# A change to a kernel

A Trainium2 kernel in raw Bass. Each change is traced through the code before it is run; then its result is given, and at the end why.

## The inputs

The reference program's inputs, by name, type and shape:

~~~text
x: float32 [16, 128, 128]
cond_1024: float32 [16, 128]
L0_cond_Wx: float32 [128, 512]
L0_cond_Wh: float32 [128, 512]
L0_cond_b: float32 [512]
L0_attn_W_theta: float32 [32, 128]
L0_attn_W_phi: float32 [32, 128]
L0_attn_W_g: float32 [128, 128]
L0_cond2_Wx: float32 [128, 512]
L0_cond2_Wh: float32 [128, 512]
L0_cond2_b: float32 [512]
L0_ffn_W1: float32 [128, 512]
L0_ffn_b1: float32 [512]
L0_ffn_W2: float32 [512, 128]
L0_ffn_b2: float32 [128]
~~~

## The kernel

This version passes the check below. Parts that the changes do not touch are left out, as marked.

~~~python
import math
from contextlib import ExitStack
import concourse.bass as bass
from concourse import mybir
def build(nc, x, cond, l1_wx, l1_wh, l1_b, w_theta, w_phi, w_g,
          l2_wx, l2_wh, l2_b, f_w1, f_b1, f_w2, f_b2, out):
    f32 = mybir.dt.float32
    bf16 = mybir.dt.bfloat16
    f16 = mybir.dt.float16
    ALU = mybir.AluOpType
    ACT = mybir.ActivationFunctionType
    NB, T, D = x.shape
    H = D
    LAT = w_theta.shape[0]
    P = 128
    CH = P // NB
    NCH = T // CH
    ITER = NCH // 2
    STEPS = 2 * CH
    NJ = f_w1.shape[1] // P
    FILL1 = [0, 4, 1, 2, 1, 4, 2, 4]
    FILL2 = [2, 2, 1, 2, 2, 3, 2, 3]
    GI, GF, GO, GG = range(4)
    SEEDED = [GG, GI, GO]
    SC_OUT = 1.0 / math.sqrt(D)
    Z_UNIT = 2.0 ** 10
    W_LOW, W_HIGH = 2.0 ** 8, 2.0 ** 18
    i32 = mybir.dt.int32
    EXPONENT = 0x7F800000
    ctx = ExitStack()
    with ctx:
        def sb(name, shape, dt=f32):
            return ctx.enter_context(nc.sbuf_tensor(name, shape, dt))
        def ps(name):
            return ctx.enter_context(nc.psum_tensor(name, [P, 512], f32))
        def sem(name):
            return ctx.enter_context(nc.semaphore(name))
        x_rows = sb("x_rows", [P, 2, D])
        xT = sb("xT", [P, NCH + 1, P])
        x2T = sb("x2T", [P, NCH + 1, P])
# ... lines 41 to 80 left out
        hist = sb("hist", [P, 2, P])
        hist_late = sb("hist_late", [P, NB, T - CH])
        rows = sb("rows", [P, 2, 2 * D])
        rows_t = sb("rows_t", [P, NB, 2 * D])
        rows0 = sb("rows0", [P, D])
        value_w = sb("value_w", [P, 4 * H])
        gate_rows = sb("gate_rows", [P, 4, H])
# ... lines 88 to 96 left out
        fbank = [ps("fbank0"), ps("fbank1")]
        gbank, ibank, cell = ps("gbank"), ps("ibank"), ps("cell")
        bankU, bankV, bankY = ps("bankU"), ps("bankV"), ps("bankY")
# ... lines 100 to 105 left out
        def shared_cols(p, g):
            if g == GO:
                return bankV[:, (2 + p) * P:(3 + p) * P]
            return (gbank if g == GG else ibank)[:, p * P:(p + 1) * P]
# ... lines 110 to 141 left out
        o_done = [sem("o_done1"), sem("o_done2")]
# ... lines 143 to 150 left out
        seeded = sem("seeded")
# ... lines 152 to 154 left out
        p_kept = sem("p_kept")
# ... lines 156 to 159 left out
        scores_ready = sem("scores_ready")
        scores_kept = sem("scores_kept")
# ... lines 162 to 166 left out
        gate_rows_ready = sem("gate_rows_ready")
        gate_rows_act = sem("gate_rows_act")
        gate_rows_dve = sem("gate_rows_dve")
        rows0_kept = sem("rows0_kept")
        early_attn_ready = sem("early_attn_ready")
        x2_first = sem("x2_first")
# ... lines 173 to 175 left out
        x2_projected = sem("x2_projected")
        hidden_ready = sem("hidden_ready")
# ... lines 178 to 183 left out
        def gate_cols(g):
            return slice(g * H, (g + 1) * H)
        x_ctb = x.rearrange("b (c t) d -> c t b d", t=CH)
        out_tb = out.rearrange("b (c t) d -> c t b d", t=CH)
        def h_unit(layer):
            return scale[layer][:, 0:1]
        def w_unit(layer):
            return scale[layer][:, 1:2]
        def h_back(layer):
            return scale[layer][:, 2:3]
        def pair_back(layer):
            return scale[layer][:, 3:4]
        def part(layer, which, g):
            return wh_parts[layer][:, which, gate_cols(g)]
        def rest_of_first(dve, g):
            dve.wait_ge(high_ready, {GG: 1, GI: 2, GO: 3}[g])
            nc.vector.scalar_tensor_tensor(out=part(0, 1, g), in0=wh[0][:, gate_cols(g)], scalar=w_unit(0),
                                           in1=part(0, 0, g), op0=ALU.mult, op1=ALU.subtract
                                           ).then_inc(parts_ready[0], 1)
        PARTS = [1 + 3, 3 + 2]
        SCALED = 10
        SET2 = 1 + 2 + 1
        def at(eng, value):
            return value if isinstance(value, int) else eng.snap(value)
# ... lines 208 to 215 left out
            def move_rows(c, slot):
                sp.wait_ge(rows_kept, c + 3)
                sp.dma_start(rows_t[c * CH:(c + 1) * CH, :, :], rows[:, slot, :]).then_inc(rows_moved[slot], 16)
# ... lines 219 to 231 left out
            def bring(i, half):
                c = i * 2 + half
                sp.wait_ge(y_ready, c)
                sp.dma_start(xres[:, half:half + 1, :], x2T[:, bass.ds(c, 1), :]).then_inc(xres_loaded[half], 16)
                sp.wait_ge(x2_projected, c)
                sp.dma_start(xin[:, 1 - half:2 - half, :], x2T[:, bass.ds(c + 1, 1), :]
                             ).then_inc(xin_loaded[1 - half], 16)
            def store(c, slot, count):
                sp.wait_ge(y_copied, count + 1)
                sp.dma_start(out_tb[c], y_sb[:, slot, :]).then_inc(y_stored[slot], 16)
# ... lines 242 to 280 left out
        UP_BANKS = [bankU, gbank, fbank[0], cell]
        @block.tensor
        def _(pe):
            def gate_out(p, g):
                return fbank[p][:, 0:P] if g == GF else shared_cols(p, g)
            def step_out(p, t, g):
                return gate_out(p, g)[:, NB * t:NB * t + NB]
            def bias_gate(layer, p, g, start=False):
                return nc.tensor.matmul(gate_out(p, g), bias[layer][:, gate_cols(g)], ones[:],
                                        start=start or g == GF, stop=False, skip_group_check=True)
            def project_gate(layer, p, g, tile):
                return nc.tensor.matmul(gate_out(p, g), wx[layer][:, gate_cols(g)], tile,
                                        start=False, stop=False, skip_group_check=True)
            warm_four = warm_w[:].unsqueeze(1).broadcast_to([P, 4, P])
            warm_three = warm_w[:].unsqueeze(1).broadcast_to([P, 3, P])
            def keep_warm(n):
                for k in range(n):
                    nc.tensor.matmul(fbank[k % 2][:, :], warm_w[:], warm_four, start=True, stop=True)
            def fill(p, n):
                for _ in range(n):
                    nc.tensor.matmul(fbank[1 - p][:, P:4 * P], warm_w[:], warm_three, start=False, stop=True,
                                     skip_group_check=True)
            def initial(layer, g):
                return nc.tensor.matmul(step_out(0, 0, g), wh[layer][:, gate_cols(g)], h0[:], start=False,
                                        stop=True, skip_group_check=True)
            def top_product(layer, out, made=2):
                pe.wait_ge(scale_made[layer], made)
                nc.tensor.matmul(out, ones[:], w_diag[:], start=True, stop=True).then_inc(top_ready[layer], 1)
            def step(layer, s, count, o_parts=None, after_seeds={}, x2_read=None, base_read=False):
                p, t = s // CH, s % CH
                def passes(h, g, parts):
                    if h is h_hi and 0 in parts and g in after_seeds:
                        pe.wait_ge(seeded, after_seeds[g])
                    for part in parts:
                        last = nc.tensor.matmul(step_out(p, t, g), wh_parts[layer][:, part, gate_cols(g)],
                                                h[:, (s - 1) % STEPS, :],
                                                start=False, stop=True, skip_group_check=True)
                    return last
                pe.wait_ge(h_ready[layer], count)
                nc.tensor.matmul(step_out(p, t, GF), whf[layer][:], ring[:, (s - 1) % STEPS, :],
                                 start=False, stop=True, skip_group_check=True).then_inc(f_ready[layer], 1)
                pe.wait_ge(hi_ready[layer], count)
                passes(h_hi, GG, (0, 1))
                passes(h_hi, GI, (0,))
                pe.wait_ge(lo_ready[layer], count)
                passes(h_lo, GG, (0, 1)).then_inc(g_ready[layer], 1)
                passes(h_hi, GI, (1,))
                passes(h_lo, GI, (0, 1)).then_inc(i_ready[layer], 1)
                if o_parts:
                    pe.wait_ge(parts_ready[layer], o_parts)
                if x2_read:
                    pe.wait_ge(x2_first, x2_read)
                if base_read:
                    pe.wait_ge(base_kept, 1)
                passes(h_hi, GO, (0, 1))
                passes(h_lo, GO, (0, 1)).then_inc(o_ready[layer], 1)
# ... lines 337 to 347 left out
            pe.wait_ge(cond_loaded, 16)
            nc.tensor.transpose(bankY[:, 0:NB], cond_rows[:], ident[0:NB, 0:NB]).then_inc(cond_transposed, 1)
            pe.wait_ge(bias1_loaded, 16)
            bias_gate(0, 0, GG, start=True)
# ... lines 352 to 357 left out
            pe.wait_ge(wh1_loaded, 16)
            initial(0, GG).then_inc(g_ready[0], 1)
            initial(0, GI).then_inc(i_ready[0], 1)
            bias_gate(0, 0, GO)
            initial(0, GO)
            project_gate(0, 0, GO, xT[:, 0, :]).then_inc(o_ready[0], 1)
            bias_gate(0, 0, GF)
            project_gate(0, 0, GF, xT[:, 0, :]).then_inc(f_ready[0], 1)
            def attention_weights():
                pe.wait_ge(attn_w_loaded, 48)
                nc.tensor.matmul(bankY[:, 0:P], wtp[:, 1, :], wtp[:, 0, :], start=True, stop=True)
                nc.tensor.matmul(bankY[:, 2 * P:3 * P], wtp[:, 0, :], wtp[:, 1, :], start=True, stop=True)
                nc.tensor.transpose(bankY[:, P:2 * P], wg_rows[:], ident[:])
                pe.wait_ge(batch_ready, 1)
                nc.tensor.matmul(bankY[:, 3 * P:4 * P], batch_of[:], batch_of[:], start=True, stop=True
                                 ).then_inc(proj_ready, 1)
            def row_products(half, bank):
                nc.tensor.matmul(bank[:, 0:2 * D], ring[:, CH * half:CH * half + CH, :].rearrange("p t b -> p (t b)"),
                                 proj[:].rearrange("p a n -> p (a n)"), start=True, stop=True).then_inc(rows_ready, 1)
            def score_products(c0, keys, q0, n):
                return nc.tensor.matmul(bankY[:, 2 * P + c0:2 * P + c0 + n], keys, queries[:, q0:q0 + n],
                                        start=True, stop=True)
            def early_attention(values, c0, q0, n):
                return nc.tensor.matmul(bankV[:, q0:q0 + n], values, scores[:, c0:c0 + n],
                                        start=False, stop=True, skip_group_check=True)
            def rhs(i, p):
                return xT[:, bass.ds(i * 2 + (p + 1), 1), :].rearrange("p c n -> p (c n)")
            def beside1(i, s, first=False, last=False):
                p, t = s // CH, s % CH
                if t == 0:
                    pe.wait_ge(rows_loaded[1 - p], i * 16 + 16 * (p + 1))
                    nc.tensor.transpose(bankU[:, 0:P], x_rows[:, 1 - p, :], ident[:]).then_inc(x_transposed, 1)
                no_history = first and p == 0
                if first and s == 1:
# ... lines 392 to 416 left out
                if t == 4 and not no_history:
                    pe.wait_ge(queries_kept, i * 2 + (p + 1))
                    pe.wait_ge(rows_kept, i * 2 + (p + 2))
                    score_products(0, ring[:, CH * (1 - p):CH * (2 - p), :].rearrange("p t b -> p (t b)"), 0, 2 * P
                                   ).then_inc(scores_ready, 1)
                if t == 2 and not last:
                    project_gate(0, 1 - p, GF, rhs(i, p))
                if first and s == 5:
                    pe.wait_ge(weights2_loaded, 96)
                    for k, g in enumerate(SEEDED):
                        nc.tensor.matmul(bankU[:, k * P:(k + 1) * P], bias[1][:, gate_cols(g)], ones[:],
                                         start=True, stop=True).then_inc(bias_spread, 1)
                elif no_history:
                    fill(0, (0, 0, 2, 2, 3, 0, 4, 3)[s])
                elif before_last and t == 1:
                    fill(p, 1)
                elif last and t >= 6:
                    fill(p, 1)
                else:
                    fill(p, FILL1[t])
                if last:
                    fill(p, {2: 1, 3: 1, 4: 1}.get(t, 0))
                    due = {3: (GG,), 5: (GI,), 6: (GO,)}
                elif no_history:
                    due = {3: (GG,), 4: (GI,), 5: (GO,)}
                else:
                    due = {3: (GG, GI), 4: (GO,)}
                for g in due.get(t, ()):
                    pe.wait_ge(seeded, t - 2 if no_history else i * 6 + (3 * p + 3))
                    pe.wait_ge(o_done[0], i * STEPS + (s + 1))
                    if last:
                        initial(1, g)
                    else:
                        project_gate(0, 1 - p, g, rhs(i, p))
                if first and s in (0, 2, 3):
                    pe.wait_ge(o_done[0], s + 1)
                    bias_gate(0, 1, SEEDED[max(s - 1, 0)]).then_inc(bias_spread, 1)
                if t == 6 and not no_history:
                    pe.wait_ge(scores_kept, i * 2 + (p + 1))
                    pe.wait_ge(o_done[0], i * STEPS + (s + 1))
                    attended = early_attention(rows[:, p, D:2 * D], 0, 0, 2 * P)
                    if last:
                        attended.then_inc(base_ready, 1)
                if last and t == 7:
                    project_gate(1, 0, GF, x2_base[:])
                    fill(p, 1)
                    pe.wait_ge(o_done[0], T)
                    project_gate(1, 0, GG, x2_base[:])
                    project_gate(1, 0, GI, x2_base[:])
            def seeds_before(c, t):
                return {1: {GG: c * 3 + 1, GI: c * 3 + 2}, 2: {GO: c * 3 + 3}}.get(t, {})
# ... lines 468 to 491 left out
            pe.wait_ge(h_ready[0], T)
            def rows_of(g, out):
                nc.tensor.matmul(out, last_keys, value_w[:, gate_cols(g)], start=True, stop=True
                                 ).then_inc(gate_rows_ready, 1)
            def attend_gate(g):
                return nc.tensor.matmul(gate_out(0, g), gate_rows[:, g, :], scores[:, 0:P], start=False, stop=True,
                                        skip_group_check=True)
            score_products(0, last_keys, 0, P).then_inc(scores_ready, 1)
            rows_of(GG, bankU[:, 0:P])
            rows_of(GI, fbank[1][:, 0:P])
            project_gate(1, 0, GO, x2_base[:])
            pe.wait_ge(scores_kept, NCH + 1)
            rows_of(GO, bankY[:, 0:P])
            pe.wait_ge(gate_rows_act, 1)
            attend_gate(GG).then_inc(g_ready[1], 1)
            rows_of(GF, bankU[:, 0:P])
            pe.wait_ge(gate_rows_dve, 1)
            attend_gate(GI).then_inc(i_ready[1], 1)
            pe.wait_ge(gate_rows_act, 2)
            attend_gate(GO).then_inc(o_ready[1], 1)
            bias_gate(1, 1, GF)
            pe.wait_ge(gate_rows_dve, 2)
            attend_gate(GF).then_inc(f_ready[1], 1)
            pe.sem_inc(x2_projected, 1)
            pe.wait_ge(parts_ready[1], PARTS[1])
            def outer_pair(q):
                if q >= 1:
                    pe.wait_ge(p_kept, q)
                for k in range(2):
                    last = nc.tensor.matmul(bankU[:, P * k:P * k + P],
                                            rows_t[:, 2 * q + k, 0:D], rows_t[:, 2 * q + k, D:2 * D],
                                            start=True, stop=True)
                last.then_inc(outer_ready, 1)
            LATE = T - STEPS
            def attend_pair(q):
                pe.wait_ge(p_kept, q + 1)
                if q >= 1:
                    pe.wait_ge(x2_done, q)
                for k in range(2):
                    last = nc.tensor.matmul(bankY[:, LATE * k:LATE * k + LATE],
                                            p_batch[:, 2 * q + k, :],
                                            hist_late[:, 2 * q + k, CH:], start=True, stop=True)
                last.then_inc(late_attn_ready, 1)
            def ffn_up(half, j, bank=bankU):
                return nc.tensor.matmul(bank[:, P * j:P * j + P],
                                        w1[:, j * P:j * P + P],
                                        ring[:, CH * half:CH * half + CH, :].rearrange("p t b -> p (t b)"),
                                        start=True, stop=True)
            def ffn_down(j):
                return nc.tensor.matmul(bankY[:, 0:D], relu[:, j, :], w2[:, j, :], start=False, stop=(j == NJ - 1))
            def residual(x2):
                return nc.tensor.matmul(bankY[:, 0:D], x2, ident[:], start=True, stop=False)
            for s in range(STEPS):
                if s > 0:
                    step(1, s, s, x2_read={2: 1, 4: 2}.get(s),
                         after_seeds={2: {GG: 3 * NCH + 1, GI: 3 * NCH + 2}, 3: {GO: 3 * NCH + 3},
                                      12: {GG: 3 * NCH + 4, GI: 3 * NCH + 5}, 13: {GO: 3 * NCH + 6}}.get(s, {}))
                if s == 0:
                    row_products(1, bankY)
                if s == 1:
                    nc.tensor.matmul(bankU[:, 0:D], hist[:, 0, :], proj[:, 1, :], start=True, stop=True
                                     ).then_inc(rows0_ready, 1)
                    fill(0, 2)
                    pe.wait_ge(rows_kept, NCH + 2)
                    pe.wait_ge(o_done[1], 2)
                    early_attention(rows[:, 0, D:2 * D], 0, 0, P).then_inc(early_attn_ready, 1)
                if s == 2:
                    score_products(0, last_keys, P, P)
                    score_products(P, hist[:, 0, :], P, P).then_inc(scores_ready, 1)
                    fill(0, 3)
                if s == 3:
                    pe.wait_ge(rows0_kept, 1)
                    pe.wait_ge(rows_moved[1], 16 * (ITER + 1))
                    pe.wait_ge(rows_moved[0], 16 * (ITER + 2))
                if 3 <= s < 3 + NB // 2:
                    outer_pair(s - 3)
                if s == 3:
                    pe.wait_ge(scores_kept, NCH + 2)
                    pe.wait_ge(o_done[1], 4)
                    early_attention(rows[:, 0, D:2 * D], 0, P, P)
                    early_attention(rows0[:], P, P, P).then_inc(early_attn_ready, 1)
                if s == 4:
                    pe.wait_ge(x2_first, 2)
                    project_gate(1, 1, GF, x2T[:, 1, :])
                if 5 <= s < 5 + NB // 2:
                    attend_pair(s - 5)
                if 4 <= s < 7:
                    pe.wait_ge(seeded, 3 * NCH + 3)
                    pe.wait_ge(o_done[1], s + 1)
                    last = project_gate(1, 1, SEEDED[s - 4], x2T[:, 1, :])
                    if s == 6:
                        last.then_inc(x2_projected, 1)
                if s in (11, 12):
                    if s == 11:
                        pe.wait_ge(p_kept, NB // 2)
                    for j in ((0, 1), (2, 3))[s - 11]:
                        last = ffn_up(0, j)
                    if s == 12:
                        last.then_inc(hidden_ready, 2)
                if s == 13:
                    pe.wait_ge(x2_done, NB // 2)
                    bias_gate(1, 0, GF)
                    fill(1, 2)
                    pe.wait_ge(seeded, 3 * NCH + 6)
                    pe.wait_ge(o_done[1], 14)
                    project_gate(1, 0, GG, x2T[:, 2, :])
                    project_gate(1, 0, GI, x2T[:, 2, :])
                if s == 14:
                    project_gate(1, 0, GF, x2T[:, 2, :])
                    residual(x2T[:, 0, :])
                    pe.wait_ge(relu_done, 4 + 2)
                    ffn_down(0)
                    ffn_down(1)
                if s == 15:
                    pe.wait_ge(relu_done, 4 + 4)
                    ffn_down(2)
                    ffn_down(3).then_inc(y_ready, 2)
                    fill(1, 2)
                    pe.wait_ge(o_done[1], 16)
                    project_gate(1, 0, GO, x2T[:, 2, :]).then_inc(x2_projected, 1)
            with pe.Fori(1, ITER) as i:
                for s in range(STEPS):
                    p, t = s // CH, s % CH
                    c = i * 2 + p
                    step(1, s, i * STEPS + s,
                         after_seeds={SEEDED[t - 1]: c * 3 + (3 * NCH + t)} if t in (1, 2, 3) else {})
                    if t == 0:
# ... lines 619 to 621 left out
                    if t == 1:
                        for j in range(2, 4):
                            last = ffn_up(1 - p, j)
                        last.then_inc(hidden_ready, 1)
                    if t == 2:
                        pe.wait_ge(xres_loaded[1 - p], i * 16 + 16)
# ... lines 628 to 648 left out
                    if t in (3, 6, 7):
                        pe.wait_ge(seeded, c * 3 + (3 * NCH + {3: 1, 6: 2, 7: 3}[t]))
                        pe.wait_ge(o_done[1], i * STEPS + (s + 1))
                        last = project_gate(1, 1 - p, {3: GG, 6: GI, 7: GO}[t], xin[:, 1 - p, :])
                        if t == 7:
                            last.then_inc(x2_projected, 1)
            pe.wait_ge(h_ready[1], T)
            for j in range(NJ):
                if j == NJ - 1:
                    pe.wait_ge(hi_ready[1], T)
                ffn_up(1, j, UP_BANKS[j]).then_inc(hidden_ready, 1)
            pe.wait_ge(xres_loaded[1], 16 * (ITER + 1))
            pe.wait_ge(y_copied, NCH + 1)
            residual(xres[:, 1, :])
            for j in range(NJ):
                if j % 2 == 0:
                    pe.wait_ge(relu_done, 4 * NCH + 1 + j // 2)
                else:
                    pe.wait_ge(relu_act_done, 1 + j // 2)
                last = ffn_down(j)
            last.then_inc(y_ready, 1)
        @block.scalar
        def _(act):
# ... lines 672 to 675 left out
            act.wait_ge(x_transposed, 1)
            nc.scalar.mul(xT[:, 0, :], bankU[:, 0:P], Z_UNIT).then_inc(xT_kept, 1)
            act.wait_ge(cond_transposed, 1)
            nc.scalar.mul(h0[:], bankY[:, 0:NB], Z_UNIT).then_inc(h0_kept, 1)
            def high_of_first(g):
                nc.scalar.mul(part(0, 0, g), wh[0][:, gate_cols(g)], w_unit(0)).then_inc(high_ready, 1)
            def keep_proj(k):
                if k == 0:
                    act.wait_ge(proj_ready, 1)
                    nc.scalar.mul(proj[:, 0, :], bankY[:, 0:P], pair_back(0))
                if k == 1:
                    nc.scalar.mul(proj[:, 1, :], bankY[:, P:2 * P], h_back(0))
                if k == 2:
                    nc.scalar.mul(proj_at[:], bankY[:, 2 * P:3 * P], pair_back(0)).then_inc(rows_kept, 1)
            def set_layer2(s):
                if s == 5:
# ... lines 692 to 700 left out
                if s == 14:
                    nc.scalar.mul(whf[1][:], wh[1][:, gate_cols(GF)], w_unit(1)).then_inc(parts_ready[1], 1)
                if s == 15:
                    nc.scalar.mul(w1[:], w1[:], h_back(1)).then_inc(set2_ready, 1)
            def step(layer, s, n, first=False, opening=False):
                p, t = s // CH, s % CH
                n1 = n + 1
                if opening:
                    act.sem_inc(f_done[layer], 1)
                else:
                    act.wait_ge(f_ready[layer], n1)
                    nc.scalar.activation(fgate[:], fbank[p][:, NB * t:NB * t + NB],
                                         ACT.Sigmoid, scale=1.0 / Z_UNIT).then_inc(f_done[layer], 1)
                if first:
                    act.wait_ge(scale_made[0], SCALED - 2)
                    high_of_first(GG)
                    high_of_first(GI)
                act.wait_ge(g_ready[layer], n1)
                nc.scalar.activation(g_slots, shared_cols(p, GG)[:, NB * t:NB * t + NB],
                                     ACT.Tanh, scale=1.0 / Z_UNIT).then_inc(scan_inputs[layer], 1)
                act.wait_ge(i_ready[layer], n1)
                nc.scalar.activation(i_slots, shared_cols(p, GI)[:, NB * t:NB * t + NB],
                                     ACT.Sigmoid, scale=1.0 / Z_UNIT).then_inc(scan_inputs[layer], 1)
                if first:
                    high_of_first(GO)
                act.wait_ge(o_ready[layer], n1)
                nc.scalar.activation(ogate[:], shared_cols(p, GO)[:, NB * t:NB * t + NB],
                                     ACT.Sigmoid, scale=1.0 / Z_UNIT).then_inc(o_done[layer], 1)
                act.wait_ge(c_ready[layer], n1)
                nc.scalar.activation(tanhc, c_psum, ACT.Tanh).then_inc(h_inputs[layer], 1)
            def keep_rows(slot, i, c, bank=bankY):
                act.wait_ge(rows_moved[slot], i * 16 + 16)
                act.wait_ge(rows_ready, c + 1)
                nc.scalar.copy(rows[:, slot, :], bank[:, 0:2 * D]).then_inc(rows_kept, 1)
            def keep_seeds(k):
                act.wait_ge(bias_spread, k + 1)
                nc.scalar.copy(seeds[0][:, k, :], shared_cols(1, SEEDED[k])).then_inc(seeded, 1)
            def seed(layer, p, kinds):
                for k in kinds:
                    nc.scalar.copy(shared_cols(1 - p, SEEDED[k]), seeds[layer][:, k, :]).then_inc(seeded, 1)
            def beside1(i, s, first=False, last=False):
                p, t = s // CH, s % CH
                if first and s == 6:
                    act.wait_ge(bias_spread, 6)
                    nc.scalar.copy(seeds[1][:].rearrange("p k n -> p (k n)"), bankU[:, 0:3 * P]
                                   ).then_inc(seeds2_kept, 1)
                if t < 2 and not (first and s < 2):
                    seed(int(last), p, ((0, 1), (2,))[t])
                if t == 1:
                    c = at(act, i * 2 + (p + 1))
                    act.wait_ge(x_transposed, i * 2 + (p + 2))
                    nc.scalar.mul(xT[:, bass.ds(c, 1), :].rearrange("p c n -> p (c n)"),
                                  bankU[:, 0:P], Z_UNIT).then_inc(xT_kept, 1)
                if first and s == 7:
                    nc.scalar.copy(same_batch[:].rearrange("p (c n) -> p c n", c=2),
                                   bankY[:, 3 * P:4 * P].unsqueeze(1).broadcast_to([P, 2, P])).then_inc(rows_kept, 1)
                if t == 2 and not (first and p == 0):
                    keep_rows(p, i, i * 2 + p)
                if first and s == 3:
                    act.sem_inc(queries_kept, 1)
                elif t == 3:
                    act.wait_ge(queries_ready, i * 2 + (p + 1))
                    nc.scalar.copy(queries[:], bankU[:, 0:2 * P]).then_inc(queries_kept, 1)
                if first and 2 <= s <= 4:
                    keep_seeds(s - 2)
# ... lines 766 to 773 left out
            with act.Fori(1, ITER - 1) as i:
                for s in range(STEPS):
                    step(0, s, i * STEPS + s)
                    beside1(i, s)
            for s in range(STEPS):
                step(0, s, (ITER - 1) * STEPS + s)
                beside1(ITER - 1, s, last=s >= CH)
            act.wait_ge(gate_rows_ready, 1)
            nc.scalar.copy(gate_rows[:, GG, :], bankU[:, 0:P]).then_inc(gate_rows_act, 1)
            act.wait_ge(gate_rows_ready, 3)
            nc.scalar.copy(gate_rows[:, GO, :], bankY[:, 0:P]).then_inc(gate_rows_act, 1)
            for s in range(STEPS):
                step(1, s, s, opening=s == 0)
                if s == 0:
                    keep_rows(0, ITER, NCH)
                seed(1, s // CH, {1: (0, 1), 2: (2,), 11: (0, 1), 12: (2,)}.get(s, ()))
                if s == 2:
                    act.wait_ge(rows0_ready, 1)
                    nc.scalar.copy(rows0[:], bankU[:, 0:D]).then_inc(rows0_kept, 1)
                if 3 <= s < 3 + NB // 2:
                    q = s - 3
                    act.wait_ge(outer_ready, q + 1)
                    nc.scalar.copy(p_batch[:, 2 * q:2 * q + 2, :].rearrange("p a n -> p (a n)"),
                                   bankU[:, 0:2 * D]).then_inc(p_kept, 1)
            with act.Fori(1, ITER) as i:
                for s in range(STEPS):
                    step(1, s, i * STEPS + s)
                    if s % CH < 3:
                        seed(1, s // CH, (s % CH,))
            for j in (1, 3):
                act.wait_ge(hidden_ready, NCH + 1 + j)
                nc.scalar.activation(relu[:, j, :], UP_BANKS[j][:, P * j:P * j + P], ACT.Relu,
                                     bias=b1[:, j:j + 1]).then_inc(relu_act_done, 1)
        @block.vector
        def _(dve):
# ... lines 809 to 811 left out
            nc.vector.memset(zeros[:], 0.0).then_inc(consts_ready, 1)
            nc.vector.memset(hist[:, 1, :], 0.0).then_inc(hist_cleared, 1)
            nc.vector.memset(units[:, 0:1], 0.5 * W_LOW * 2.0 ** 5).then_inc(units_set, 1)
            nc.vector.memset(units[:, 1:2], 0.5 * W_LOW * 2.0 ** -5).then_inc(units_set, 1)
# ... lines 816 to 820 left out
            def most_of(out, cols, layer, loaded):
                dve.wait_ge(loaded, 16)
                nc.vector.tensor_reduce(out, wh[layer][:, cols], axis=mybir.AxisListType.X, op=ALU.max,
                                        apply_absolute_value=True).then_inc(scale_made[layer], 1)
            def spread_most(layer, made):
                dve.wait_ge(scale_made[layer], made)
                nc.vector.tensor_scalar(w_diag[:], ident[:], w_most[layer][:], 1.0 / Z_UNIT, ALU.mult,
                                        ALU.mult).then_inc(scale_made[layer], 1)
            def top_of(layer, top):
                dve.wait_ge(top_ready[layer], 1)
                nc.vector.tensor_reduce(w_top[:], top, axis=mybir.AxisListType.X, op=ALU.max
                                        ).then_inc(scale_made[layer], 1)
            def power_of(layer, made):
                dve.wait_ge(scale_made[layer], made)
                nc.vector.tensor_tensor(out=w_pow[:].bitcast(i32), in0=w_top[:].bitcast(i32), in1=exponent[:],
                                        op=ALU.bitwise_and).then_inc(scale_made[layer], 1)
                dve.wait_ge(scale_made[layer], made + 1)
                nc.vector.tensor_scalar(w_pow[:], w_pow[:], W_LOW, W_HIGH, ALU.max, ALU.min
                                        ).then_inc(scale_made[layer], 1)
            def inverse_of(layer, made):
                dve.wait_ge(scale_made[layer], made)
                nc.vector.tensor_tensor(out=w_inv[:].bitcast(i32), in0=w_pow[:].bitcast(i32), in1=exponent[:],
                                        op=ALU.bitwise_xor).then_inc(scale_made[layer], 1)
            def units_of(layer, made):
                nc.vector.tensor_scalar(scale[layer][:, 0:1], w_pow[:], 2.0 ** 5 / W_LOW, None,
                                        ALU.mult).then_inc(scale_made[layer], 1)
                dve.wait_ge(scale_made[layer], made)
                nc.vector.tensor_scalar(scale[layer][:, 1:3], units[:], w_inv[:], None,
                                        ALU.mult).then_inc(scale_made[layer], 1)
            def fills_of(layer, made):
                dve.wait_ge(scale_made[layer], made)
                nc.vector.tensor_scalar(unit_fill[layer][:], ones[:, 0:NB], h_unit(layer), 1.0 / Z_UNIT,
                                        ALU.mult, ALU.mult).then_inc(scale_made[layer], 1)
                nc.vector.tensor_scalar(scale[layer][:, 3:4], h_back(layer), h_back(layer), SC_OUT,
                                        ALU.mult, ALU.mult).then_inc(scale_made[layer], 1)
# ... lines 856 to 865 left out
            rest_of_first(dve, GG)
            def step(layer, s, n, first=False, opening=False):
                n1 = n + 1
                if not opening:
                    dve.wait_ge(f_done[layer], n1)
                    nc.vector.tensor_tensor(out=fc_slots, in0=fgate[:], in1=c_psum,
                                            op=ALU.mult).then_inc(scan_inputs[layer], 1)
                dve.wait_ge(scan_inputs[layer], n * 3 + 3)
                nc.vector.tensor_tensor_scan(out=c_scan, data0=scan_mul, data1=scan_add, initial=0.0,
                                             op0=ALU.mult, op1=ALU.add).then_inc(c_ready[layer], 1)
                if first:
                    rest_of_first(dve, GI)
                dve.wait_ge(o_done[layer], n1)
                if first:
                    dve.wait_ge(scale_made[0], SCALED - 1)
                nc.vector.tensor_tensor(out=ogate_h[:], in0=ogate[:], in1=unit_fill[layer][:],
                                        op=ALU.mult).then_inc(h_inputs[layer], 1)
                dve.wait_ge(h_inputs[layer], n * 2 + 2)
                nc.vector.tensor_tensor(out=ring[:, s, :], in0=tanhc, in1=ogate_h[:],
                                        op=ALU.mult).then_inc(h_ready[layer], 1)
                nc.vector.tensor_tensor(out=h_hi[:, s, :], in0=tanhc, in1=ogate_h[:],
                                        op=ALU.mult).then_inc(hi_ready[layer], 1)
                dve.wait_ge(hi_ready[layer], n1)
                nc.vector.tensor_tensor(out=h_lo[:, s, :], in0=ring[:, s, :], in1=h_hi[:, s, :],
                                        op=ALU.subtract).then_inc(lo_ready[layer], 1)
                if first:
                    rest_of_first(dve, GO)
            def keep_scores(n):
                nc.vector.tensor_tensor(out=scores[:, 0:n], in0=bankY[:, 2 * P:2 * P + n], in1=same_batch[:, 0:n],
                                        op=ALU.mult).then_inc(scores_kept, 1)
            def early_x2(c):
                dve.wait_ge(early_attn_ready, c + 1)
                nc.vector.scalar_tensor_tensor(out=x2T[:, c, :], in0=xT[:, c, :], scalar=1.0 / Z_UNIT,
                                               in1=bankV[:, P * c:P * c + P], op0=ALU.mult, op1=ALU.add
                                               ).then_inc(x2_first, 1)
            def beside1(i, s):
                p, t = s // CH, s % CH
                if t == 5 and isinstance(i, int) and i == 0 and p == 0:
                    dve.sem_inc(scores_kept, 1)
                elif t == 5:
                    dve.wait_ge(scores_ready, i * 2 + (p + 1))
                    keep_scores(2 * P)
                first = isinstance(i, int) and i == 0
                if t == CH - 1 and first:
                    keep_first(p)
                if t == CH - 1 and p == 0 and not first:
                    keep_late(0, i * STEPS - CH)
                if s == 0 and not first:
                    keep_late(1, i * STEPS - STEPS)
            def keep_first(p):
                nc.vector.tensor_copy(hist[:, p, :].rearrange("p (t b) -> p t b", b=NB),
                                      ring[:, CH * p:CH * p + CH, :]).then_inc(hist_done, 1)
            def keep_late(p, at_col):
                nc.vector.tensor_copy(hist_late[:, :, bass.ds(at_col, CH)].rearrange("p b t -> p t b"),
                                      ring[:, CH * p:CH * p + CH, :]).then_inc(hist_done, 1)
            def rest_of_second(cols):
                dve.wait_ge(parts_ready[1], 2)
                nc.vector.tensor_tensor(out=wh_parts[1][:, 1, cols], in0=wh_rest[:, cols], in1=wh_parts[1][:, 0, cols],
                                        op=ALU.subtract).then_inc(parts_ready[1], 1)
# ... lines 925 to 952 left out
            for s in range(STEPS):
# ... lines 954 to 958 left out
                                            bankY[:, 2 * P:4 * P], h_back(0), None, ALU.mult
                                            ).then_inc(value_w_kept, 1)
                if s == STEPS - 2:
                    dve.wait_ge(base_ready, 1)
                    nc.vector.scalar_tensor_tensor(out=x2_base[:], in0=xT[:, 0, :], scalar=1.0 / Z_UNIT,
                                                   in1=bankV[:, 0:P], op0=ALU.mult, op1=ALU.add
                                                   ).then_inc(base_kept, 1)
            dve.wait_ge(scores_ready, NCH + 1)
            keep_scores(P)
            dve.wait_ge(gate_rows_ready, 2)
            nc.vector.tensor_copy(gate_rows[:, GI, :], fbank[1][:, 0:P]).then_inc(gate_rows_dve, 1)
            dve.wait_ge(lo_ready[0], T)
            nc.vector.memset(fc_slots, 0.0).then_inc(scan_inputs[1], 1)
            dve.wait_ge(scale_made[1], SCALED + 4)
            dve.wait_ge(gate_rows_ready, 4)
            nc.vector.tensor_copy(gate_rows[:, GF, :], bankU[:, 0:P]).then_inc(gate_rows_dve, 1)
            def late_x2(q):
                dve.wait_ge(late_attn_ready, q + 1)
                nc.vector.scalar_tensor_tensor(out=late(x2T)[:, 2 * q:2 * q + 2],
                                               in0=late(xT)[:, 2 * q:2 * q + 2], scalar=1.0 / Z_UNIT,
                                               in1=bankY[:, 0:2 * (T - STEPS)].rearrange(
                                                   "p (b c t) -> p b c t", b=2, t=CH),
                                               op0=ALU.mult, op1=ALU.add).then_inc(x2_done, 1)
            def late(tile):
                return tile[:, 2:NCH, :].rearrange("p c (t b) -> p b c t", b=NB)
            dve.sem_inc(y_copied, 2)
            dve.sem_inc(relu_done, 4)
            def relu_block(j, bank=bankU):
                nc.vector.tensor_scalar(relu[:, j, :], bank[:, P * j:P * j + P],
                                        b1[:, j:j + 1], 0.0, ALU.add, ALU.max).then_inc(relu_done, 1)
            for s in range(STEPS):
                step(1, s, s, opening=s == 0)
                if s == 0:
                    keep_late(1, T - STEPS)
                if s in (1, 3):
                    early_x2(s // 2)
                if s == 2:
                    dve.wait_ge(scores_ready, NCH + 2)
                    keep_scores(2 * P)
                if 5 <= s < 5 + NB // 2:
                    late_x2(s - 5)
                if s == 13:
                    dve.wait_ge(hidden_ready, 2)
                    relu_block(0)
                    relu_block(1)
                if s == 14:
                    relu_block(2)
                    relu_block(3)
# ... lines 1007 to 1011 left out
            with dve.Fori(1, ITER) as i:
                for s in range(STEPS):
# ... lines 1014 to 1016 left out
                    if t == 2:
                        dve.wait_ge(hidden_ready, c + 1)
                    if 2 <= t < 2 + NJ:
                        relu_block(t - 2)
# ... lines 1021 to 1026 left out
            for j in (0, 2):
                dve.wait_ge(hidden_ready, NCH + 1 + j)
                relu_block(j, UP_BANKS[j])
            dve.wait_ge(y_ready, NCH + 1)
            nc.vector.tensor_tensor(out=y_sb[:, 1, :], in0=bankY[:, 0:D], in1=b2[:], op=ALU.add).then_inc(y_copied, 1)
_INS = ['x', 'cond_1024', 'L0_cond_Wx', 'L0_cond_Wh', 'L0_cond_b', 'L0_attn_W_theta', 'L0_attn_W_phi', 'L0_attn_W_g',
        'L0_cond2_Wx', 'L0_cond2_Wh', 'L0_cond2_b', 'L0_ffn_W1', 'L0_ffn_b1', 'L0_ffn_W2', 'L0_ffn_b2']
def kernel(**inputs):
# ... lines 1035 to 1040 left out
    for name in _INS:
        a = _np.ascontiguousarray(inputs[name])
        arrays[f"in_{name}_dram"] = a
        args.append(nc.dram_tensor(f"in_{name}_dram", a.shape, _mybir.dt.from_np(a.dtype), kind="ExternalInput").ap())
    x = inputs['x']
    out = nc.dram_tensor("out_0_dram", tuple(x.shape), _mybir.dt.float32, kind="ExternalOutput").ap()
# ... lines 1047 to 1050 left out
~~~

## The check

Each version is built for the chip and then run in the instruction-level simulator with its race detector on. The run must end, and the outputs must be finite and agree with the reference within bounds. A version can fail by a data race, a semaphore race, a deadlock, NaN or inf, wrong values, a read of memory that it has not written, or a refusal by the build. The simulator fills memory that was never written with NaN and refuses most reads of bytes that still belong to an earlier tile. The race detector takes semaphore waits and drains, with what follows from them, as order. Queue order serves between TensorE's matmuls and transposes, except in the row-tile case below; on another engine it does not order a compute instruction's write after an earlier compute instruction's read, whatever the distance. It also counts as data races, when nothing orders them, two engines on one PSUM bank and 32-partition quadrant, reads included; two matmuls from different row tiles of one tiling mode into one bank and quadrant; and two Pool instructions in which different Q7 cores both read or both write the same 16 partitions, the cores being counted from each operand's start partition. A wait on an engine's compute instruction covers its earlier compute instructions. Most reads of SBUF or PSUM bytes last written under another tensor's name are refused, padding included.

## Change 1, to the kernel above

~~~diff
--- before.py
+++ after.py
@@ -430,13 +430,13 @@
                     fill(0, (0, 0, 2, 2, 3, 0, 4, 3)[s])
                 elif before_last and t == 1:
                     fill(p, 1)
-                elif last and t >= 6:
+                elif last and t == 6:
                     fill(p, 1)
                 else:
                     fill(p, FILL1[t])
                 if last:
                     fill(p, {2: 1, 3: 1, 4: 1}.get(t, 0))
-                    due = {3: (GG,), 5: (GI,), 6: (GO,)}
+                    due = {3: (GG,), 4: (GO,), 5: (GI,)} if last else {3: (GG,), 5: (GI,), 7: (GO,)}
                 elif no_history:
                     due = {3: (GG,), 4: (GI,), 5: (GO,)}
                 else:
@@ -499,18 +499,19 @@
             score_products(0, last_keys, 0, P).then_inc(scores_ready, 1)
             rows_of(GG, bankU[:, 0:P])
             rows_of(GI, fbank[1][:, 0:P])
+            rows_of(GF, fbank[1][:, P:2 * P])
             project_gate(1, 0, GO, x2_base[:])
             pe.wait_ge(scores_kept, NCH + 1)
             rows_of(GO, bankY[:, 0:P])
             pe.wait_ge(gate_rows_act, 1)
             attend_gate(GG).then_inc(g_ready[1], 1)
-            rows_of(GF, bankU[:, 0:P])
             pe.wait_ge(gate_rows_dve, 1)
             attend_gate(GI).then_inc(i_ready[1], 1)
             pe.wait_ge(gate_rows_act, 2)
             attend_gate(GO).then_inc(o_ready[1], 1)
+            row_products(1, bankY)
+            pe.wait_ge(gate_rows_dve, 2)
             bias_gate(1, 1, GF)
-            pe.wait_ge(gate_rows_dve, 2)
             attend_gate(GF).then_inc(f_ready[1], 1)
             pe.sem_inc(x2_projected, 1)
             pe.wait_ge(parts_ready[1], PARTS[1])
@@ -543,70 +544,68 @@
                 return nc.tensor.matmul(bankY[:, 0:D], x2, ident[:], start=True, stop=False)
             for s in range(STEPS):
                 if s > 0:
-                    step(1, s, s, x2_read={2: 1, 4: 2}.get(s),
-                         after_seeds={2: {GG: 3 * NCH + 1, GI: 3 * NCH + 2}, 3: {GO: 3 * NCH + 3},
+                    step(1, s, s, x2_read={3: 1, 4: 2}.get(s),
+                         after_seeds={1: {GO: 3 * NCH + 1}, 2: {GG: 3 * NCH + 2, GI: 3 * NCH + 3},
                                       12: {GG: 3 * NCH + 4, GI: 3 * NCH + 5}, 13: {GO: 3 * NCH + 6}}.get(s, {}))
                 if s == 0:
-                    row_products(1, bankY)
+                    fill(0, 1)
                 if s == 1:
                     nc.tensor.matmul(bankU[:, 0:D], hist[:, 0, :], proj[:, 1, :], start=True, stop=True
                                      ).then_inc(rows0_ready, 1)
-                    fill(0, 2)
                     pe.wait_ge(rows_kept, NCH + 2)
+                    score_products(0, last_keys, P, P)
+                    score_products(P, hist[:, 0, :], P, P).then_inc(scores_ready, 1)
                     pe.wait_ge(o_done[1], 2)
                     early_attention(rows[:, 0, D:2 * D], 0, 0, P).then_inc(early_attn_ready, 1)
                 if s == 2:
-                    score_products(0, last_keys, P, P)
-                    score_products(P, hist[:, 0, :], P, P).then_inc(scores_ready, 1)
-                    fill(0, 3)
+                    fill(0, 2)
+                    pe.wait_ge(rows0_kept, 1)
+                    pe.wait_ge(scores_kept, NCH + 2)
+                    pe.wait_ge(o_done[1], 3)
+                    early_attention(rows[:, 0, D:2 * D], 0, P, P)
+                    early_attention(rows0[:], P, P, P).then_inc(early_attn_ready, 1)
                 if s == 3:
-                    pe.wait_ge(rows0_kept, 1)
+                    pe.wait_ge(x2_first, 1)
+                    project_gate(1, 1, GF, x2T[:, 1, :])
+                    fill(0, 1)
+                    pe.wait_ge(seeded, 3 * NCH + 3)
+                    pe.wait_ge(o_done[1], 4)
+                    project_gate(1, 1, GG, x2T[:, 1, :])
+                    project_gate(1, 1, GI, x2T[:, 1, :])
+                if s == 4:
                     pe.wait_ge(rows_moved[1], 16 * (ITER + 1))
                     pe.wait_ge(rows_moved[0], 16 * (ITER + 2))
-                if 3 <= s < 3 + NB // 2:
-                    outer_pair(s - 3)
-                if s == 3:
-                    pe.wait_ge(scores_kept, NCH + 2)
-                    pe.wait_ge(o_done[1], 4)
-                    early_attention(rows[:, 0, D:2 * D], 0, P, P)
-                    early_attention(rows0[:], P, P, P).then_inc(early_attn_ready, 1)
-                if s == 4:
-                    pe.wait_ge(x2_first, 2)
-                    project_gate(1, 1, GF, x2T[:, 1, :])
+                if s == 12:
+                    pe.wait_ge(p_kept, NB // 2)
+                    ffn_up(0, 0)
+                    ffn_up(0, 1)
+                if 4 <= s < 4 + NB // 2:
+                    outer_pair(s - 4)
                 if 5 <= s < 5 + NB // 2:
                     attend_pair(s - 5)
-                if 4 <= s < 7:
-                    pe.wait_ge(seeded, 3 * NCH + 3)
-                    pe.wait_ge(o_done[1], s + 1)
-                    last = project_gate(1, 1, SEEDED[s - 4], x2T[:, 1, :])
-                    if s == 6:
-                        last.then_inc(x2_projected, 1)
-                if s in (11, 12):
-                    if s == 11:
-                        pe.wait_ge(p_kept, NB // 2)
-                    for j in ((0, 1), (2, 3))[s - 11]:
-                        last = ffn_up(0, j)
-                    if s == 12:
-                        last.then_inc(hidden_ready, 2)
+                if s == 4:
+                    pe.wait_ge(o_done[1], 5)
+                    project_gate(1, 1, GO, x2T[:, 1, :]).then_inc(x2_projected, 1)
                 if s == 13:
+                    ffn_up(0, 2)
+                    ffn_up(0, 3).then_inc(hidden_ready, 2)
+                    bias_gate(1, 0, GF)
                     pe.wait_ge(x2_done, NB // 2)
-                    bias_gate(1, 0, GF)
-                    fill(1, 2)
                     pe.wait_ge(seeded, 3 * NCH + 6)
                     pe.wait_ge(o_done[1], 14)
                     project_gate(1, 0, GG, x2T[:, 2, :])
-                    project_gate(1, 0, GI, x2T[:, 2, :])
                 if s == 14:
-                    project_gate(1, 0, GF, x2T[:, 2, :])
                     residual(x2T[:, 0, :])
                     pe.wait_ge(relu_done, 4 + 2)
                     ffn_down(0)
                     ffn_down(1)
+                    pe.wait_ge(o_done[1], 15)
+                    project_gate(1, 0, GI, x2T[:, 2, :])
                 if s == 15:
                     pe.wait_ge(relu_done, 4 + 4)
                     ffn_down(2)
                     ffn_down(3).then_inc(y_ready, 2)
-                    fill(1, 2)
+                    project_gate(1, 0, GF, x2T[:, 2, :])
                     pe.wait_ge(o_done[1], 16)
                     project_gate(1, 0, GO, x2T[:, 2, :]).then_inc(x2_projected, 1)
             with pe.Fori(1, ITER) as i:
@@ -780,18 +779,19 @@
                 beside1(ITER - 1, s, last=s >= CH)
             act.wait_ge(gate_rows_ready, 1)
             nc.scalar.copy(gate_rows[:, GG, :], bankU[:, 0:P]).then_inc(gate_rows_act, 1)
-            act.wait_ge(gate_rows_ready, 3)
+            act.wait_ge(gate_rows_ready, 4)
             nc.scalar.copy(gate_rows[:, GO, :], bankY[:, 0:P]).then_inc(gate_rows_act, 1)
             for s in range(STEPS):
                 step(1, s, s, opening=s == 0)
                 if s == 0:
+                    seed(1, 0, (2,))
                     keep_rows(0, ITER, NCH)
-                seed(1, s // CH, {1: (0, 1), 2: (2,), 11: (0, 1), 12: (2,)}.get(s, ()))
-                if s == 2:
+                seed(1, s // CH, {1: (0, 1), 11: (0, 1), 12: (2,)}.get(s, ()))
+                if s == 1:
                     act.wait_ge(rows0_ready, 1)
                     nc.scalar.copy(rows0[:], bankU[:, 0:D]).then_inc(rows0_kept, 1)
-                if 3 <= s < 3 + NB // 2:
-                    q = s - 3
+                if 4 <= s < 4 + NB // 2:
+                    q = s - 4
                     act.wait_ge(outer_ready, q + 1)
                     nc.scalar.copy(p_batch[:, 2 * q:2 * q + 2, :].rearrange("p a n -> p (a n)"),
                                    bankU[:, 0:2 * D]).then_inc(p_kept, 1)
@@ -965,13 +965,12 @@
                                                    ).then_inc(base_kept, 1)
             dve.wait_ge(scores_ready, NCH + 1)
             keep_scores(P)
-            dve.wait_ge(gate_rows_ready, 2)
+            dve.wait_ge(gate_rows_ready, 3)
             nc.vector.tensor_copy(gate_rows[:, GI, :], fbank[1][:, 0:P]).then_inc(gate_rows_dve, 1)
+            nc.vector.tensor_copy(gate_rows[:, GF, :], fbank[1][:, P:2 * P]).then_inc(gate_rows_dve, 1)
             dve.wait_ge(lo_ready[0], T)
             nc.vector.memset(fc_slots, 0.0).then_inc(scan_inputs[1], 1)
             dve.wait_ge(scale_made[1], SCALED + 4)
-            dve.wait_ge(gate_rows_ready, 4)
-            nc.vector.tensor_copy(gate_rows[:, GF, :], bankU[:, 0:P]).then_inc(gate_rows_dve, 1)
             def late_x2(q):
                 dve.wait_ge(late_attn_ready, q + 1)
                 nc.vector.scalar_tensor_tensor(out=late(x2T)[:, 2 * q:2 * q + 2],
@@ -990,11 +989,14 @@
                 step(1, s, s, opening=s == 0)
                 if s == 0:
                     keep_late(1, T - STEPS)
-                if s in (1, 3):
-                    early_x2(s // 2)
+                if s == 1:
+                    dve.wait_ge(scores_ready, NCH + 2)
+                    dve.wait_ge(early_attn_ready, 1)
+                    keep_scores(2 * P)
                 if s == 2:
-                    dve.wait_ge(scores_ready, NCH + 2)
-                    keep_scores(2 * P)
+                    early_x2(1)
+                if s == 3:
+                    early_x2(0)
                 if 5 <= s < 5 + NB // 2:
                     late_x2(s - 5)
                 if s == 13:
~~~

### Trace

1. The hunks, in order.
- PE `beside1`: the filler at `last`, t=7 goes from 1 to `FILL1[7]` = 4. In `due`, GO's `initial(1, GO)` moves from t=6 to t=4 (bankV).
- PE between layers: `rows_of(GF)` moves to `fbank[1][:, P:2P]`. `row_products(1, bankY)` moves ahead of layer 2. `wait gate_rows_dve 2` goes before `bias_gate(1, 1, GF)`.
- PE opening 16 steps of layer 2: score products at s=1, early attention at s=1 and 2, x2 projections at s=3 and 4, outer pairs from s=4, `ffn_up` at s=12 and 13, later projections at s=13 to 15 (bankU, bankV, bankY, gbank, ibank, fbank).
- ACT: GO gate rows wait for 4; GO seed at s=0; `rows0` at s=1; `p_batch` copies from s=4.
- DVE: both gate rows come from fbank[1] after count 3. `keep_scores(2P)` at s=1, `early_x2(1)` at s=2, `early_x2(0)` at s=3.

2. Sizes: the eight-entry `FILL1`, indexed by t, gives CH=8, NB=16, STEPS=16, NB//2=8. All PSUM names existed before. In the `last` half p=1, so `fill(1, 4)` writes `fbank[0][:, P:4P]`, while the F gate uses 0:P and has `start=False`. No printed reader takes the filler columns of fbank[0].

3. Is `initial(1, GO)` at t=4 early? The loop waits `seeded >= i*6+6`, which is 3*NCH at i=ITER-1, and ACT seeds only at t<2. It also waits `o_done[0] >= i*STEPS + s + 1`, so ACT's bankV read is over. Early attention at t=6 adds to columns 0:2P and this adds to 2P:3P, so their order does not matter. DVE's `x2_base` read of bankV follows `base_ready`, signalled by that attention. Part of `beside1` is left out; the printed bankV users agree.

4. Gate rows. `gate_rows_ready` now counts GG=1, GI=2, GF=3, GO=4. ACT waits 1 for bankU and 4 for bankY; DVE waits 3 for both fbank[1] halves. Two `start=True` groups share fbank[1], but the Trainium skill (PSUM page) says a start clears bits and not data, and neither group accumulates later. PE next writes fbank[1] at `bias_gate(1, 1, GF)`, after `gate_rows_dve` 2. That wait also covers `gate_rows[:, GF, :]`, read by `attend_gate(GF)`.

5. Does the earlier `rows_of(GF)` read `value_w` before it is written? The printed source of that DVE write is `bankY[:, 2P:4P]`, 256 columns wide. GI=0 and GF=1 are the first two 128-column blocks of `value_w`. The left-out lines hide the destination, but a 256-column half holding GI holds GF too, and `rows_of(GI)` was already issued at this point.

6. `row_products(1, bankY)` overwrites columns 0:2D. ACT's GO gate-row read of 0:P is closed by `gate_rows_act` 2, DVE's score read by `scores_kept` NCH+1. Its input ring[8:16] is complete after `h_ready[0]` T and is next overwritten at layer 2, s=8. ACT's `keep_rows(0, ITER, NCH)` waits `rows_ready` NCH+1 and makes `rows_kept` NCH+2, from 1 (proj) + 1 (same_batch) + (NCH-1) + 1. PE waits for that before the s=1 score products go to bankY.

7. Seeds. `SEEDED` = [GG, GI, GO], so kind 2 is GO. ACT s=0 gives 3NCH+1 = GO; s=1 gives +2 = GG, +3 = GI; s=11 gives +4, +5; s=12 gives +6. The PE keys `{1: GO +1, 2: GG +2, GI +3}` match. Can the s=0 seed on bankV meet a PE write? `attend_gate(GO)` precedes `o_ready[1]`, which ACT has waited for. The next PE bankV write is step 1's GO, held by `seeded`. The overwritten 3P:4P was last read by ACT in layer 1; PE's `h_ready[0]` T wait follows DVE's wait on that `o_done`, so ACT's later `o_ready[1]` wait orders read and write. At s=1 the GG and GI seeds follow ACT's reads of gbank and ibank, and step 2's PE writes there wait.

8. Scores and rows0. PE s=1: rows0 product to bankU, `rows_kept` NCH+2, two products to `bankY[:, 2P:4P]`, `scores_ready` NCH+2, `o_done` 2, then early attention reading the old `scores[:, 0:P]`. DVE s=1 waits `scores_ready` and `early_attn_ready` 1 before it overwrites `scores`. That added wait closes the write-after-read. PE s=2 waits `rows0_kept`, `scores_kept` NCH+2 and `o_done` 3 before chunk 1's two attentions. ACT makes `rows0` at s=1 after PE's s=1 product, so no cycle arises: DVE step 1 finishes before its wait, and ACT step 1 needs only that.

9. Is reversing `early_x2` consistent with the counts? `early_x2(1)` waits `early_attn_ready` 2 and makes `x2_first` 1; `early_x2(0)` makes 2. PE s=3 waits 1 and reads `x2T[:, 1, :]`, the chunk just written. On bankV: DVE reads columns P:2P at s=2, and PE step 3's GO waits `x2_first` 1 through `x2_read={3: 1}`. DVE reads 0:P at s=3 after `o_done` 4; PE s=3 touches only fbank[1], gbank and ibank, and step 4's GO waits 2. ACT's step 3 and 4 output reads follow those PE passes. Step 2 needs no such wait, since DVE has no bankV read before it.

10. Projections. At s=3, GG and GI follow `seeded` +3 and `o_done` 4. At s=4, GO follows `o_done` 5 and gives `x2_projected` 2. At s=13, GG follows `x2_done` 8, `seeded` +6 and `o_done` 14; at s=14, GI follows `o_done` 15; at s=15, GF goes to fbank[0], idle in steps 8 to 15 apart from the fills, after `bias_gate(1, 0, GF)` at s=13; GO follows `o_done` 16. All four gates are projected once before the loop, and the `x2_projected` total is unchanged.

11. Outer pairs q=0..7 run at s=4..11 on PE and ACT. At s=5 `outer_pair(1)` and `attend_pair(0)` both need `p_kept` 1, made by ACT at s=4. At s=11 `outer_pair(7)` needs 7, made at s=10. At s=12 `ffn_up(0, 0)` needs 8, made at s=11, and `attend_pair(7)` needs 8 and `x2_done` 7, made by DVE at s=11. rows0's bankU read is closed by `rows0_kept`. The rows_moved waits moved along with the first `outer_pair`. Slot 0 implies two initial units and ITER moves, ITER+2 in all; slot 1 reaches ITER+1. The initial units lie in left-out lines, but the keep_rows thresholds need them.

12. FFN: `hidden_ready` 2 comes at PE s=13 and DVE waits for it at s=13 after its own step. PE's following waits are `x2_done` 8 (DVE s=12), `seeded` +6 and `o_done` 14, none needing the relus. Relus 0,1 feed s=14 and relus 2,3 feed s=15. `residual` overwrites bankY after `x2_done` 8, so `late_x2` has finished reading. `ffn_up` reads ring[0:8], rewritten only in the next loop.

13. Weighing: no fault followed from any printed line. The riskiest new access is DVE's reversed bankV reads beside PE's output-gate matmuls, closed by `x2_read={3: 1, 4: 2}`; next is the early overwrite of `scores`, closed by `dve.wait_ge(early_attn_ready, 1)`. What remains is in the left-out SP and layer 1 lines. The forecast is a pass.

Verdict before the run: it passes the check (chance of passing: 86 in 100).

### Result

The version passed the check.

## Why change 1 passed

A near version failed with a data race:

~~~text
PsumBankConflict: PSUM bank conflict (core 0): DVE READ(bankV) and the earlier PE WRITE(bankV) both use PSUM bank 6, partitions 0-31, and nothing orders them: the earlier instruction is PE instruction #2207 and engine DVE is only synchronized with PE instructions through #2204.
Prior Instruction I-1485 :  PE Matmult wait:S[o_done2]>=5 out=[dt.float32@bankV_set+384:[[512, 128], [1, 128]]] in=[dt.float32@x2T_set+128:[[2176, 128], [1, 128]], dt.float32@wx2_set+256:[[512, 128], [1, 128]]] start_tensor_calc=False stop_tensor_calc=False tile_size=(128, 128) tile_position=(0, 0)  update:S[x2_projected]++1
[cut]
~~~

From that version to this one:

~~~diff
--- before.py
+++ after.py
@@ -545,6 +545,6 @@
             for s in range(STEPS):
                 if s > 0:
-                    step(1, s, s, x2_read={3: 1, 5: 2}.get(s),
-                         after_seeds={2: {GG: 3 * NCH + 1, GI: 3 * NCH + 2}, 4: {GO: 3 * NCH + 3},
+                    step(1, s, s, x2_read={3: 1, 4: 2}.get(s),
+                         after_seeds={1: {GO: 3 * NCH + 1}, 2: {GG: 3 * NCH + 2, GI: 3 * NCH + 3},
                                       12: {GG: 3 * NCH + 4, GI: 3 * NCH + 5}, 13: {GO: 3 * NCH + 6}}.get(s, {}))
                 if s == 0:
@@ -569,5 +569,5 @@
                     project_gate(1, 1, GF, x2T[:, 1, :])
                     fill(0, 1)
-                    pe.wait_ge(seeded, 3 * NCH + 2)
+                    pe.wait_ge(seeded, 3 * NCH + 3)
                     pe.wait_ge(o_done[1], 4)
                     project_gate(1, 1, GG, x2T[:, 1, :])
@@ -585,5 +585,4 @@
                     attend_pair(s - 5)
                 if s == 4:
-                    pe.wait_ge(seeded, 3 * NCH + 3)
                     pe.wait_ge(o_done[1], 5)
                     project_gate(1, 1, GO, x2T[:, 1, :]).then_inc(x2_projected, 1)
@@ -786,6 +785,7 @@
                 step(1, s, s, opening=s == 0)
                 if s == 0:
+                    seed(1, 0, (2,))
                     keep_rows(0, ITER, NCH)
-                seed(1, s // CH, {1: (0, 1), 3: (2,), 11: (0, 1), 12: (2,)}.get(s, ()))
+                seed(1, s // CH, {1: (0, 1), 11: (0, 1), 12: (2,)}.get(s, ()))
                 if s == 1:
                     act.wait_ge(rows0_ready, 1)
@@ -996,5 +996,5 @@
                 if s == 2:
                     early_x2(1)
-                if s == 4:
+                if s == 3:
                     early_x2(0)
                 if 5 <= s < 5 + NB // 2:
~~~

The place that could most easily break is bankV, where DVE's `early_x2(0)` reads columns 0:P while PE later writes output-gate columns of the same bank. In this version DVE runs `early_x2(0)` at s=3, which brings `x2_first` to 2. PE's `step(1, 4, ...)` waits for that through `x2_read={3: 1, 4: 2}` before its first GO pass. The GO projection at s=4 comes later on PE, so it is covered too.

The near version read at s=4 and had `x2_read={3: 1, 5: 2}`. Its s=4 projection waited only on `seeded` and `o_done` 5. The message names exactly that write: `bankV_set+384`, `wait:S[o_done2]>=5`, updating `x2_projected`. The DVE reader is unnamed and is likely `early_x2(0)`. DVE followed PE only through #2204, and the projection is #2207. Disjoint columns did not help.

The deciding rule is that two engines on one PSUM bank and quadrant need an order, reads included. The message and the Trainium skill's PSUM page agree on it. The earlier read, `early_x2(1)` at s=2, is closed by `x2_first` 1 before step 3's GO passes.

On a chip. No chip run of this version is shown, and a pass in the simulator leaves that open.

The trace in hindsight. The forecast was right. Step 9 decided it, by pairing both reversed reads with the `x2_read` counts.

Four wordings are false:
- Step 2: "the F gate uses 0:P and has `start=False`". `bias_gate` uses `start=start or g == GF`, so its GF matmul starts True.
- Step 2: "No printed reader takes the filler columns of fbank[0]". At the end `relu_block(2, UP_BANKS[2])` reads `fbank[0][:, 2P:3P]`; `ffn_up(1, 2, UP_BANKS[2])` overwrites those columns with `start=True` first.
- Step 9: "DVE has no bankV read before it". The `x2_base` operation reads `bankV[:, 0:P]` in layer 1.
- Step 10: "apart from the fills". No printed fill remains in s=8 to 15; both `fill(1, 2)` are removed.

None touches the result. Steps 3, 5, 11 and 13 leaned on left-out lines; the simulator pass settles those doubts for the checker only.

To carry over. When a projection or a read of a shared PSUM bank moves between steps, check that the reader's completion count is awaited before the first later write by another engine to that bank and quadrant, including writes to other columns.
